# A change to a kernel

A Trainium2 kernel in raw Bass. Each change is traced through the code before it is run; then its result is given, and at the end why.

## The kernel

This version passes the check below. Parts that the changes do not touch are left out, as marked.

~~~python
import concourse.bass as bass
from concourse import mybir
F32, BF16 = mybir.dt.float32, mybir.dt.bfloat16
I32, U32 = mybir.dt.int32, mybir.dt.uint32
ALU, ACT, AX = mybir.AluOpType, mybir.ActivationFunctionType, mybir.AxisListType
P = 128
BIG = 1.0e30
EPS = 1.0e-5
NEG_SLOPE = 0.2
def ceil_div(a, b):
    return -(-a // b)
class Arena:
    def __init__(self, nc, nbytes):
        self.words = nbytes // 4
        self.whole = nc.alloc_sbuf_tensor("arena", [P, self.words], F32)
        self.used = 0
    def take(self, *dims, dtype=F32):
        n = 1
        for d in dims:
            n *= d
        size = 2 if dtype == BF16 else 4
        words = ceil_div(n * size, 4)
        words += words % 2
        assert self.used + words <= self.words, (self.used, words, self.words)
        view = self.whole[:, self.used:self.used + words]
        self.used += words
        if dtype != F32:
            view = view.bitcast(dtype)
        view = view[:, 0:n]
        if len(dims) == 2:
            return view.rearrange("p (a b) -> p a b", a=dims[0])
        if len(dims) == 3:
            return view.rearrange("p (a b c) -> p a b c", a=dims[0], b=dims[1])
        return view
class Own:
    def __init__(self, engine, sem):
        self.engine, self.sem, self.n, self.passed = engine, sem, 0, 0
# ... lines 38 to 41 left out
    def wait(self, n=None):
        n = self.n if n is None else n
        if n > self.passed:
            self.engine.wait_ge(self.sem, n)
            self.passed = n
# ... lines 47 to 53 left out
        self.member, self.groups, self.n, self.prefix = member, groups, n, prefix
# ... lines 55 to 68 left out
def build(nc, dr, out):
    N, D = dr["x"].shape
    E = dr["src"].shape[0]
    H, HD = dr["L0_gnn_al1"].shape
    NT, ET = ceil_div(N, P), ceil_div(E, P)
# ... lines 74 to 76 left out
    K = D // P
    ROW = D + H
    G = 4
# ... lines 80 to 83 left out
    CI = CG * G
    NC = ceil_div(NI, CI)
    RING, LAG = 12, 6
# ... lines 87 to 89 left out
    EX = [dr[n].shape[0] for n in ("L0_ffn_b1p", "L1_ffn_b1")]
    FF = [dr[n].shape[1] for n in ("L0_ffn_b1p", "L1_ffn_b1")]
    NTILES = [(2 * N + e * (P - 1)) // P for e in EX]
# ... lines 93 to 99 left out
    sem = nc.alloc_semaphore
    vo, ao = Own(nc.vector, sem("vector_step")), Own(nc.scalar, sem("scalar_step"))
    bank = [nc.alloc_psum_tensor(f"bank{i}", [P, 512], F32)[:, :] for i in range(8)]
    x = sbuf("x_nodes", [P, NT, D])
    ident = sbuf("ident", [P, P])
# ... lines 105 to 118 left out
    arena = Arena(nc, 171 * 1024)
# ... lines 120 to 132 left out
    gat_base, arena.used = arena.used, arena.used - NT * ROW + NC * (P + 2)
# ... lines 134 to 138 left out
    arena.used = gat_base
# ... lines 140 to 148 left out
    expert_rows = [dram(f"expert_rows{n}", (NTILES[n] * P, D)) for n in range(2)]
    tile_expert = [dram(f"expert_of_tile{n}", (P,), I32) for n in range(2)]
    norm_table = dram("norm_table", (N, D))
    tile_regs_v = [nc.vector.alloc_register(f"node_tile_v{i}") for i in range(G)]
    chunk_regs_v = [nc.vector.alloc_register(f"chunk_tile_v{i}") for i in range(CI)]
    chunk_regs_t = [nc.tensor.alloc_register(f"chunk_tile_t{i}") for i in range(CI)]
# ... lines 155 to 160 stand in the diff
    tile_no = arena.take(ET)[0:1, :]
    before = arena.take(NIC, ET)
    edge_tile = arena.take(NIC)
# ... lines 164 to 194 left out
    def items_gpsimd(g):
        g.memset(ident, 0.0).then_inc(pool_set, 1)
# ... lines 197 to 214 left out
    def items_scalar(a):
        n_pad = ET * P - E
        a.wait_ge(pads, 5)
        for rows, whole, pad in ((src_rows, dr["src"], pad_node), (dst_rows, dr["dst"], pad_far)):
            a.dma_start(rows[0:E].rearrange("(a b) -> a b", a=16),
                        whole.rearrange("(a b) -> a b", a=16)).then_inc(rows_landed, 16)
            a.dma_start(rows[E:ET * P].unsqueeze(0), pad[:, 0:n_pad]).then_inc(rows_landed, 16)
        with nc.allow_non_contiguous_dma(reason="the first dst of each edge tile"):
            a.dma_start(first_i, dr["dst"][0:(ET - 1) * P + 1:P].unsqueeze(0)).then_inc(rows_landed, 16)
    def items_sync(q):
        half = (NT - 1) // 2
        for a, b in ((0, half), (half, NT - 1)):
            q.dma_start(x[:, a:b, :],
                        dr["x"][a * P:b * P, :].rearrange("(t p) d -> p t d", p=P)).then_inc(x_landed, 16)
        q.wait_ge(pads, 1)
        q.dma_start(x[0:LAST, NT - 1, :], dr["x"][(NT - 1) * P:N, :]).then_inc(x_landed, 16)
# ... lines 231 to 234 left out
        q.dma_start(item_tile_row, item_tile[0:NI].unsqueeze(0)).then_inc(item_row_landed, 16)
# ... lines 236 to 241 left out
        q.dma_start(key_stream[0:1].unsqueeze(0), pad_lane[:, 0:1]).then_inc(stream_written, 16)
# ... lines 243 to 248 left out
        for at, first, n in ((1, 1, P), (0, 0, 1), (P + 1, P + 1, 1)):
# ... lines 250 to 254 left out
    def items_tensor(p):
# ... lines 256 to 259 left out
        for c in range(NIC):
            p.transpose(bank[2][:, c * P:(c + 1) * P], local[:, c, :], ident).then_inc(items_psum, 1)
        p.wait_ge(items_ready, SRC_READY)
        for c in range(NIC):
            p.transpose(bank[3][:, c * P:(c + 1) * P], src_f[:, c, :], ident).then_inc(items_psum, 1)
# ... lines 265 to 313 left out
    def masks_vector(v):
# ... lines 315 to 338 left out
        for d in range(2):
            v.tensor_tensor(lane_spread[:, d, :, :], spread(lane_masks[:, d, :], 2, CI),
                            spread(sel_item[:, d, :], 1, NC), ALU.mult).then_inc(masks_ready, 1)
# ... lines 342 to 359 left out
    var_ready = sem("variances_ready")
    root_ready = sem("deviations_ready")
    def ln_stats(v, use, tile_ready):
# ... lines 363 to 369 left out
        v.tensor_scalar(rstd, mean_var[:, :, 1], EPS, None, ALU.add).then_inc(var_ready, 1)
        v.wait_ge(root_ready, use + 1)
        vo(v.reciprocal(rstd, rstd))
        vo.wait()
    def ln_root(a, use):
        a.wait_ge(var_ready, use + 1)
# ... lines 376 to 378 left out
    arena.used = gat_base
# ... lines 380 to 395 left out
    after_work, arena.used = arena.used, work_at
    rows_in = arena.take(4, D)
    rows_T = arena.take(2, K * P)
    feats = arena.take(3, ROW)
    arena.used = max(arena.used, after_work)
# ... lines 401 to 411 left out
    arena.used = ring_at + NT * D
# ... lines 413 to 417 left out
    arena.used = ring_end[0]
# ... lines 419 to 433 left out
    SQ = len(by_source.chunks)
    sort_to_tile, sort_to_row = sort_tile, sort_dst.bitcast(F32)
    arena.used = max(arena.used, ring_end[1])
# ... lines 437 to 548 left out
    def gat_scalar(a, layer):
# ... lines 550 to 560 left out
        for s in range(NG + LAG):
# ... lines 562 to 571 left out
            if s >= LAG:
                g = s - LAG
                n, at = group(g), (g % 3) * G
# ... lines 575 to 583 left out
            if k is not None:
                n, at = chunk(k), (k * CI) % (RING * G)
# ... lines 586 to 679 left out
    def lanes_turn_tensor(p, layer, k):
        n, at = chunk(k), (k * CI) % (RING * G)
# ... lines 682 to 790 left out
    def message_vector(v, layer, g):
        n, at = group(g), (g % RING) * G
# ... lines 793 to 796 left out
    def add_vector(v, layer, g, lo, hi):
# ... lines 798 to 800 left out
        for o in range(lo, min(hi, group(g))):
            i = g * G + o
            r = v.snap(chunk_regs_v[i % CI], min_val=0, max_val=NT - 1)
            at = bass.ds(r * ROW, ROW)
# ... lines 805 to 830 left out
    def carry_vector(v, layer, k):
# ... lines 832 to 845 left out
        for d, row in ((0, now[:, 0:CI]), (1, now[:, CI:2 * CI][:, ::-1])):
            v.tensor_tensor(carry_hot[:, d, :, :], spread(ident[0:H, 0:H], 1, CI), spread(row, 2, H),
                            ALU.mult).then_inc(carry_hot_ready, 1)
# ... lines 849 to 857 left out
    def logit_vector(v, layer, k):
        m, at = chunk(k), (k * CI) % (RING * G)
# ... lines 860 to 885 left out
    bucket_kept = sem("bucket_kept")
    def bucket_product(p, b, q):
        count, bk, cols = b.place(q)
        free = count - len(set(b.banks))
        if free > 0:
            p.wait_ge(bucket_kept, free)
# ... lines 892 to 894 left out
    def bucket_totals(v, b, q):
# ... lines 896 to 898 left out
        v.tensor_copy(b.run.rearrange("p (b g) -> p b g", b=b.n)[:, :, lo:hi],
                      bank[bk][:, 0:cols].rearrange("p (g b) -> p b g", b=b.n)).then_inc(bucket_kept, 1)
    def bucket_scan(v, b):
# ... lines 902 to 906 left out
        v.wait_ge(bucket_kept, b.first + len(b.chunks))
# ... lines 908 to 927 left out
    def bucket_positions(v, b, q, to):
# ... lines 929 to 933 left out
        v.tensor_tensor(w, bank[bk][:, 0:cols].rearrange("p (g b) -> p g b", b=b.n), base,
                        ALU.add).then_inc(bucket_kept, 1)
        v.wait_ge(bucket_kept, count)
# ... lines 937 to 966 left out
    def sort_sync_begin(q):
# ... lines 968 to 970 left out
        for whole, to in ((dr["src"], sort_src), (dr["dst"], sort_dst)):
            q.dma_start(to[:, 0:N_COL - 1],
                        whole[0:FULL].rearrange("(p c) -> p c", p=P)).then_inc(sort_in_landed, 16)
            q.dma_start(to[0:E - FULL, N_COL - 1:N_COL], whole[FULL:E].unsqueeze(1)).then_inc(sort_in_landed, 16)
    def sort_sync_end(q):
# ... lines 976 to 979 left out
        q.dma_start(sorted_tile_row, sorted_tile[0:NI].unsqueeze(0)).then_inc(sorted_row_landed, 16)
# ... lines 981 to 1036 left out
    def expert_space(layer, base, w1):
        m = Place()
        n_exp, F = EX[layer], FF[layer]
        FC = m.FC = F // P
        ntiles = NTILES[layer]
        arena.used = base
        m.w1 = arena.take(n_exp, K, F) if w1 is None else w1
        w2_at = arena.used
        m.w2 = arena.take(n_exp, FC, D)
        w2_end = arena.used
        now_at = arena.used
        m.w1_now = arena.take(2, K, F)
        if layer == 0:
            arena.used = now_at
# ... lines 1051 to 1060 stand in the diff
        m.slot_token = arena.take(MT, dtype=U32)
        work_at = arena.used
        m.rows = arena.take(4, D)
        m.rows_T = arena.take(2, K, 2 * P)
        m.hid_s = arena.take(FC, 2 * P) if layer == 0 else None
        arena.used = w2_at
        m.logits = arena.take(NT, n_exp)
        m.hit = arena.take(2, NT, n_exp)
        m.probs = arena.take(NT, n_exp)
        m.tmp = arena.take(NT, n_exp)
        m.one = arena.take(4, NT)
        member = arena.take(2 * NT, n_exp, dtype=BF16)
        prefix = arena.take(2 * NT * n_exp + 1)
# ... lines 1074 to 1078 left out
        m.bias_r = arena.take(n_exp)
# ... lines 1080 to 1085 left out
        m.member = member
        m.b = Buckets(member, 2 * NT, n_exp, prefix, work, small, (2, 3), 2 * SQ + 2 * layer)
        arena.used = work_at
        m.tin = arena.take(4, D)
        m.tin_T = arena.take(2, K, P)
        m.hid = arena.take(2, FC, P)
        m.tout = arena.take(2, D)
# ... lines 1093 to 1098 stand in the diff
        m.y = arena.take(4, D)
        m.st = arena.take(4, 10)
        return m
    arena.used = 0
    w1_next = arena.take(EX[1], K, FF[1])
# ... lines 1104 to 1119 left out
    spaces = [expert_space(0, 0, None), expert_space(1, after_w1, w1_next)]
# ... lines 1121 to 1123 left out
    bias_landed = sem("expert_biases_landed")
# ... lines 1125 to 1127 left out
    next_landed = sem("next_w1_landed")
    token_landed = [sem(f"token_rows_written{i}") for i in range(4)]
    token_row = sem("token_row_normed")
# ... lines 1131 to 1136 stand in the diff
    pairs_ready = sem("pairs_to_slots")
    tokens_psum = sem("slot_tokens_product")
    slots_ready = sem("slot_tokens_ready")
    tiles_ready = sem("tile_experts_ready")
    tile_row_landed = sem("tile_row_landed")
    shared_row = sem("shared_row_normed")
    shared_turned = sem("shared_row_turned")
# ... lines 1144 to 1151 stand in the diff
    tile_out_landed = [sem(f"expert_tile_out{i}") for i in range(2)]
    tile_out_from = [0, 0]
    tin_psum = sem("expert_tile_turned")
    w1_now_ready = sem("expert_w1_now")
    tin_T_ready = sem("expert_tile_T_ready")
    bcol_ready = sem("expert_bias_now")
    first_psum = sem("expert_hidden_product")
    hid_ready = sem("expert_hidden_ready")
    second_psum = sem("expert_output_product")
    tout_ready = sem("expert_output_ready")
# ... lines 1162 to 1165 left out
    def qi(layer, q):
        return layer * NTILES[0] + q + 1
# ... lines 1168 to 1174 left out
    def hid_value(layer, q, f):
        return layer * NTILES[0] * (FF[0] // P) + q * (FF[layer] // P) + f + 1
    MOE = [("L0_ffn_W1p", "L0_ffn_b1p", "L0_ffn_W2p", "L0_ffn_b2p", "L0_ffn_Wr"),
           ("L1_ffn_w1", "L1_ffn_b1", "L1_ffn_w2", "L1_ffn_b2", "L1_ffn_gate_w")]
    ACTS = (ACT.Gelu, ACT.Relu)
    PAIRS = [list(range(a, min(NT, a + 2))) for a in range(0, NT, 2)]
    N_BIAS = (EX[0] + 3, EX[0] + 3 + EX[1] + 1)
    def experts_sync(q, layer):
        m = spaces[layer]
        n_exp = EX[layer]
        w1, b1, w2, b2, router = (dr[n] for n in MOE[layer])
        if layer == 0:
            q.wait_ge(x_ready, NT)
# ... lines 1188 to 1196 stand in the diff
            if layer == 0:
                q.dma_start(m.b1s, dr["L0_ffn_b1s"].rearrange("(c p) -> p c", p=P)).then_inc(bias_landed, 16)
            for e in range(n_exp):
                q.dma_start(m.b1[:, e, :], b1[e].rearrange("(c p) -> p c", p=P)).then_inc(bias_landed, 16)
        if layer == 0:
            q.dma_start(m.w1s, dr["L0_ffn_W1s"].rearrange("(k p) f -> p k f", p=P)).then_inc(shared_landed, 16)
            q.dma_start(m.w2s, dr["L0_ffn_W2s"].rearrange("(c p) d -> p c d", p=P)).then_inc(shared_landed, 16)
            for e in range(n_exp):
# ... lines 1205 to 1213 left out
        q.dma_start(m.tile_row[:, 0:NTILES[layer]],
                    tile_expert[layer][0:NTILES[layer]].unsqueeze(0)).then_inc(tile_row_landed, 16)
        q.wait_ge(slots_ready, layer + 1)
        q.wait_ge(mask_ready, layer + 1)
        for e in range(n_exp):
            q.dma_start(m.w2[:, e, :, :], w2[e].rearrange("(c p) d -> p c d", p=P)).then_inc(w2_landed, 16)
        for i in range(NTILES[layer]):
            q.wait_ge(tout_ready, qi(layer, i))
            q.dma_start(expert_rows[layer][i * P:(i + 1) * P, :], m.tout[:, i % 2, :]).then_inc(tile_out_landed[i % 2], 16)
    def experts_gpsimd(g, layer):
# ... lines 1224 to 1231 left out
        if layer == 0:
            g.wait_ge(x_shared, NT)
        else:
            g.wait_ge(router_psum, 2 * NT)
        for q in range(NTILES[layer] + 3):
            if q < NTILES[layer]:
                if q >= 4:
                    g.wait_ge(tin_psum, 2 * qi(layer, q - 4))
# ... lines 1240 to 1247 left out
        g.wait_ge(second_psum, qi(layer, NTILES[layer] - 1))
        for q in range(2):
            g.wait_ge(tile_out_landed[q], tile_out_from[q] + 16 * tile_count(layer, NTILES[layer] - 2 + q, 2))
        for i in range(NT + 1):
            if i < NT:
                if i >= 4:
                    g.wait_ge(pair_added, 2 * (layer * NT + i - 3))
                for k in range(2):
                    at = k * NT + i
# ... lines 1257 to 1265 left out
    def experts_scalar(a, layer):
        m = spaces[layer]
        n_exp, FC = EX[layer], m.FC
        ln_root(a, 1 if layer == 0 else 3)
        for j in range(NT):
            n = layer * NT + j + 1
            a.wait_ge(token_turned, 2 * n)
            if j >= 2:
# ... lines 1274 to 1282 stand in the diff
                if c == 0:
                    shared_turn_scalar(a, 0)
                n = len(PAIRS[c]) * P
                for f in range(FC):
                    a.wait_ge(hid_psum, c * FC + f + 1)
                    if c and f == 0:
# ... lines 1289 to 1300 stand in the diff
            a.wait_ge(x_shared, NT)
        else:
            a.wait_ge(router_psum, 2 * NT)
            a.wait_ge(bias_landed, 16 * N_BIAS[1])
        a.wait_ge(tile_row_landed, 32 * (layer + 1))
        bias_scalar(a, layer, 0)
        for q in range(NTILES[layer]):
            if q + 1 < NTILES[layer]:
                bias_scalar(a, layer, q + 1)
            s = q % 2
            a.wait_ge(bcol_ready, qi(layer, q))
            if q >= 2:
                a.wait_ge(second_psum, qi(layer, q - 2))
            for f in range(FC):
                if f % 4 == 0:
                    a.wait_ge(first_psum, first_value(layer, q, f // 4))
                a.activation(m.hid[:, s, f, :], bank[2 + s * 2 + f // 4][:, f % 4 * P:(f % 4 + 1) * P], ACTS[layer],
                             bias=m.bcol[:, s, f:f + 1]).then_inc(hid_ready, 1)
        if layer == 1:
            last_scalar(a)
    def shared_turn_scalar(a, c):
        m = spaces[0]
        for i, j in enumerate(PAIRS[c]):
            a.wait_ge(shared_turned, 2 * (j + 1))
            if c >= 2:
                a.wait_ge(hid_psum, (c - 1) * m.FC)
            a.activation(m.rows_T[:, c % 2, :, i * P:(i + 1) * P],
                         bank[i][:, 0:K * P].rearrange("p (k n) -> p k n", k=K), ACT.Copy).then_inc(shared_T, 1)
    def bias_scalar(a, layer, q):
        m = spaces[layer]
        if q >= 2:
            a.wait_ge(hid_ready, hid_value(layer, q - 2, m.FC - 1))
        a.reg_load(exp_s, m.tile_row[:, q:q + 1])
        r = a.snap(exp_s, min_val=0, max_val=EX[layer] - 1)
        a.activation(m.bcol[:, q % 2, :], m.b1_flat[:, bass.ds(r * m.FC, m.FC)], ACT.Copy).then_inc(bcol_ready, 1)
    def experts_tensor(p, layer):
        m = spaces[layer]
        n_exp, FC = EX[layer], m.FC
        for j in range(NT + 1):
            if j < NT:
# ... lines 1341 to 1344 left out
                for k in range(K):
                    p.transpose(bank[j % 2][:, k * P:(k + 1) * P], m.rows[:, j % 4, k * P:(k + 1) * P],
                                ident).then_inc(token_turned, 1)
            if j:
                i = j - 1
                n = layer * NT + i + 1
                p.wait_ge(token_T, n)
# ... lines 1352 to 1358 stand in the diff
            for c in range(len(PAIRS)):
                shared_tensor(p, c)
            p.wait_ge(x_shared, NT)
        else:
            for step in range(5):
                rank_tensor(p, layer, step)
        p.wait_ge(tile_row_landed, 32 * (layer + 1))
        p.wait_ge(w2_landed, 16 * (EX[0] + layer * EX[1]))
        turn_tensor(p, layer, 0)
        for q in range(NTILES[layer]):
            s = q % 2
            if q + 1 < NTILES[layer]:
                turn_tensor(p, layer, q + 1)
            p.wait_ge(w1_now_ready, qi(layer, q))
            p.wait_ge(tin_T_ready, qi(layer, q))
            for f0 in range(0, FC, 4):
                hb = 2 + s * 2 + f0 // 4
                if q >= 2:
                    p.wait_ge(hid_ready, hid_value(layer, q - 2, min(FC, f0 + 4) - 1))
                for f in range(f0, min(FC, f0 + 4)):
                    for k in range(K):
                        o = p.matmul(bank[hb][:, (f - f0) * P:(f - f0 + 1) * P], m.w1_now[:, s, k, f * P:(f + 1) * P],
                                     m.tin_T[:, s, k, :], start=(k == 0), stop=(k == K - 1))
                o.then_inc(first_psum, 1)
# ... lines 1383 to 1390 stand in the diff
        if step == 0:
            p.wait_ge(mask_ready, layer + 1)
            for q in range(nq):
                bucket_product(p, m.b, q)
        if step == 2:
            for q in range(nq):
                bucket_product(p, m.b, nq + q)
        if step == 4:
            p.wait_ge(pairs_ready, layer + 1)
            for q in range(2 * NT):
                o = p.matmul(bank[4][:, 0:NTILES[layer]], m.to_row[:, q, :], m.to_tile[:, q, :], start=(q == 0),
                             stop=(q == 2 * NT - 1))
            o.then_inc(tokens_psum, 1)
    def shared_tensor(p, c):
        m = spaces[0]
        n_exp, FC = EX[0], m.FC
        half, n = c % 2, len(PAIRS[c]) * P
        if c == 0:
# ... lines 1409 to 1419 stand in the diff
            if c * FC + f >= 4:
                p.wait_ge(hid_s_ready, c * FC + f - 3)
            for k in range(K):
# ... lines 1423 to 1447 stand in the diff
        m = spaces[0]
# ... lines 1449 to 1455 stand in the diff
    def turn_tensor(p, layer, q):
        m = spaces[layer]
        p.wait_ge(tile_in_landed[q % 4], 16 * tile_count(layer, q, 4))
        if q >= 2:
            p.wait_ge(tin_T_ready, qi(layer, q - 2))
        for k in range(K):
            p.transpose(bank[q % 2][:, k * P:(k + 1) * P], m.tin[:, q % 4, k * P:(k + 1) * P],
                        ident).then_inc(tin_psum, 1)
    def second_tensor(p, layer, q):
        m = spaces[layer]
        s = q % 2
        p.wait_ge(hid_ready, hid_value(layer, q, m.FC - 1))
        if q >= 2:
            p.wait_ge(tout_ready, qi(layer, q - 2))
        p.reg_load(exp_t, m.tile_row[:, q:q + 1])
        r = p.snap(exp_t, min_val=0, max_val=EX[layer] - 1)
        for f in range(m.FC):
            o = p.matmul(bank[6 + s][:, 0:D], m.hid[:, s, f, :], m.w2_flat[:, bass.ds(r * (m.FC * D) + f * D, D)],
                         start=(f == 0), stop=(f == m.FC - 1))
        o.then_inc(second_psum, 1)
    def experts_vector(v, layer):
        m = spaces[layer]
        n_exp = EX[layer]
# ... lines 1479 to 1483 left out
        for i in range(NT):
            if i >= 4:
# ... lines 1486 to 1494 stand in the diff
            vo.wait()
        top1, top2, den, s4 = (m.one[:, i, :] for i in range(4))
        def over(row):
            return spread(row, 2, n_exp)
        score = m.logits
        if layer == 0:
            vo(v.tensor_reduce(top1, m.logits, AX.X, ALU.max))
            vo.wait()
            v.tensor_tensor(m.probs, m.logits, over(top1), ALU.subtract).then_inc(probs_in, 1)
            v.wait_ge(probs_out, 1)
            vo(v.tensor_reduce(den, m.probs, AX.X, ALU.add))
# ... lines 1506 to 1512 left out
        for k, best in ((0, top1), (1, top2)):
            from_ = score if k == 0 else m.tmp
            hit = m.hit[:, k, :, :]
            vo(v.tensor_reduce(best, from_, AX.X, ALU.max))
            vo.wait()
            vo(v.tensor_tensor(hit, from_, over(best), ALU.is_lt))
            vo.wait()
            vo(v.scalar_tensor_tensor(hit, hit, float(P), order, ALU.mult, ALU.add))
            vo.wait()
            vo(v.tensor_reduce(s4, hit, AX.X, ALU.min))
            vo.wait()
            vo(v.tensor_tensor(hit, order, over(s4), ALU.is_equal))
            vo.wait()
# ... lines 1526 to 1531 stand in the diff
            vo(v.reciprocal(den, den))
            vo.wait()
            vo(v.tensor_tensor(m.pair_w[:, 0, :], top1, den, ALU.mult))
            vo(v.tensor_tensor(m.pair_w[:, 1, :], top2, den, ALU.mult))
        else:
            v.tensor_tensor(top2, top2, top1, ALU.subtract).then_inc(probs_in, 1)
            v.wait_ge(probs_out, 2)
            vo(v.tensor_scalar(den, top2, 1.0, None, ALU.add))
            vo.wait()
            vo(v.reciprocal(m.pair_w[:, 0, :], den))
            vo.wait()
            vo(v.tensor_tensor(m.pair_w[:, 1, :], top2, m.pair_w[:, 0, :], ALU.mult))
        v.wait_ge(vec_set, 3)
# ... lines 1545 to 1567 stand in the diff
                rank_vector(v, layer, step)
            v.wait_ge(router_psum, 2 * NT)
        for j in range(NT - 4, NT):
            v.wait_ge(token_landed[j % 4], 16 * slot_count(layer, j, 4))
        now_vector(v, layer, 0)
        for q in range(NTILES[layer]):
            if q + 1 < NTILES[layer]:
# ... lines 1575 to 1577 left out
        tout_vector(v, layer, NTILES[layer] - 1)
        if layer == 0:
            v.wait_ge(x_shared, NT)
            for j in range(NT):
                v.wait_ge(picked_landed[j % 4], picked_landed_from[j % 4] + 32 * slot_count(0, j, 4))
                v.scalar_tensor_tensor(x[:, j, :], m.picked[:, j % 4, 0, :], m.pair_w[:, 0, j:j + 1], x[:, j, :],
                                       ALU.mult, ALU.add).then_inc(pair_added, 1)
                v.wait_ge(pair_added, 2 * j + 1)
                v.scalar_tensor_tensor(x[:, j, :], m.picked[:, j % 4, 1, :], m.pair_w[:, 1, j:j + 1], x[:, j, :],
                                       ALU.mult, ALU.add).then_inc(pair_added, 1)
        else:
            last_vector(v)
    def rank_vector(v, layer, step):
        m = spaces[layer]
        b, ntiles = m.b, NTILES[layer]
        s4 = m.one[:, 3, :]
        if step == 0:
            for q in range(len(b.chunks)):
                bucket_totals(v, b, q)
        if step == 1:
            bucket_scan(v, b)
        if step == 2:
            for q in range(len(b.chunks)):
                bucket_positions(v, b, q, m.pos)
        if step == 3:
            vo.wait()
            vo(v.tensor_copy(m.pair_at, m.pos))
            vo(v.tensor_scalar(s4[:, 0:1], valid_row, -1.0, None, ALU.add))
            for k in range(2):
                at = k * NT + NT - 1
                vo.wait()
                vo(v.tensor_tensor(m.pos[:, at:at + 1], m.pos[:, at:at + 1], s4[:, 0:1], ALU.add))
            vo.wait()
            split(v, m.pos, m.pos_i, m.at_tile, m.at_row)
        if step == 4:
            vo.wait()
            vo(v.tensor_tensor(m.to_row, spread(iota, 1, 2 * NT), spread(m.at_row, 2, P), ALU.is_equal))
            vo(v.tensor_tensor(m.to_tile, spread(iota[:, 0:ntiles], 1, 2 * NT), spread(m.at_tile, 2, ntiles),
                               ALU.is_equal))
            for k in range(2):
                vo(v.tensor_scalar(m.token[:, k, :], iota[:, 0:NT], float(P), iota_item[:, 0:1], ALU.mult, ALU.add))
            vo.wait()
            v.tensor_tensor(m.to_tile, m.to_tile, spread(m.token.rearrange("p k j -> p (k j)"), 2, ntiles),
                            ALU.mult).then_inc(pairs_ready, 1)
        if step == 5:
            v.wait_ge(tokens_psum, layer + 1)
# ... lines 1624 to 1629 stand in the diff
            s = (c % 2) * 2 + i
            if c == 0:
                for old in range(NT - 4, NT):
                    if old % 4 == s:
                        v.wait_ge(token_landed[s], 16 * slot_count(0, old, 4))
            if c >= 2:
                v.wait_ge(shared_turned, 2 * (PAIRS[c - 2][i] + 1))
            elif c == 1:
                v.wait_ge(token_landed[s], 16 * slot_count(0, max(o for o in range(NT) if o % 4 == s), 4))
            ln_row(v, m.rows[:, s, :], j).then_inc(shared_row, 1)
    def now_vector(v, layer, q):
        m = spaces[layer]
        s, KF = q % 2, K * FF[layer]
        if q == 0:
            if layer == 0:
                v.wait_ge(w1_landed, 16 * EX[0])
            else:
                v.wait_ge(next_landed, 16 * EX[1])
# ... lines 1648 to 1650 left out
        v.reg_load(exp_v, m.tile_row[:, q:q + 1])
        r = v.snap(exp_v, min_val=0, max_val=EX[layer] - 1)
        v.tensor_copy(m.w1_now[:, s, :, :].rearrange("p k f -> p (k f)"),
                      m.w1_flat[:, bass.ds(r * KF, KF)]).then_inc(w1_now_ready, 1)
        v.wait_ge(tin_psum, 2 * qi(layer, q))
        v.tensor_copy(m.tin_T[:, s, :, :],
                      bank[s][:, 0:K * P].rearrange("p (k n) -> p k n", k=K)).then_inc(tin_T_ready, 1)
    def tout_vector(v, layer, q):
        m = spaces[layer]
        s = q % 2
# ... lines 1661 to 1667 stand in the diff
    wT_ready = sem("mean_weights_T_ready")
    sd_ready = sem("sorted_dst_ready")
    ring_ones = sem("mean_ring_ones")
# ... lines 1671 to 1684 left out
    def mean_sync(q):
        q.wait_ge(pair_added, 2 * NT)
        sorted_back_sync(q)
        for n, name in ((0, "L1_gnn_W1"), (1, "L1_gnn_W2")):
            q.dma_start(wa[:, n, :, :], dr[name].rearrange("(o p) i -> p o i", p=P)).then_inc(mean_w_landed, 16)
        for n, name in ((0, "L1_gnn_b1"), (1, "L1_gnn_b2")):
            q.dma_start(b12[:, n, :], dr[name].partition_broadcast(P)).then_inc(mean_w_landed, 16)
        for n, name in ((0, "L1_ffn_gamma"), (1, "L1_ffn_beta")):
            q.dma_start(gamma_beta[:, n, :], dr[name].partition_broadcast(P)).then_inc(mean_w_landed, 16)
# ... lines 1694 to 1697 left out
        for e in range(EX[1]):
            q.dma_start(w1_next[:, e, :, :],
                        dr["L1_ffn_w1"][e].rearrange("(k p) f -> p k f", p=P)).then_inc(next_landed, 16)
# ... lines 1701 to 1714 left out
    def mean_scalar(a):
        ln_root(a, 2)
        for j in range(2 * NT):
# ... lines 1718 to 1720 left out
            a.activation(n_T[:, j % 2, :], bank[j % 2][:, 0:K * P], ACT.Copy).then_inc(turned_T, 1)
    def turn_mean_tensor(p, j, rows):
        if j >= 2:
            p.wait_ge(turned_T, j - 1)
        for k in range(K):
            p.transpose(bank[j % 2][:, k * P:(k + 1) * P], rows[:, k * P:(k + 1) * P], ident).then_inc(turned_psum, 1)
    def product_tensor(p, j):
        which = j // NT
# ... lines 1729 to 1737 left out
    def mean_tensor(p):
        for n in range(2):
# ... lines 1740 to 1742 left out
            for o in range(K):
                for i in range(K):
                    p.transpose(bank[4 + n][:, (i * K + o) * P:(i * K + o + 1) * P], wa[:, n, o, i * P:(i + 1) * P],
                                ident).then_inc(wT_psum, 1)
# ... lines 1747 to 1770 left out
    def mean_vector(v):
# ... lines 1772 to 1800 left out
        for g in range(NG):
# ... lines 1802 to 1821 left out
            for k in range(n):
                i = g * G + k
                r = v.snap(tile_regs_v[k], min_val=0, max_val=NT - 1)
                at = bass.ds(r * (D + 2), D + 2)
# ... lines 1826 to 1835 left out
        for i in range(NT + 2):
            if i < NT:
                if i >= 4:
                    v.wait_ge(turned_psum, 2 * (NT + i - 3))
                v.tensor_scalar(means[:, i % 4, :], sums[:, i, 0:D], r_cnt[:, i:i + 1], None,
                                ALU.mult).then_inc(mean_row, 1)
# ... lines 1842 to 1857 left out
    def gamma_gpsimd(g, j):
        y = spaces[1].y[:, j % 4, :]
        g.wait_ge(scaled_in, j + 1)
        g.tensor_tensor(y, y, gamma_beta[:, 0, :], ALU.mult).then_inc(scaled, 1)
    def last_sync(q):
        m = spaces[1]
        q.wait_ge(second_psum, qi(1, NTILES[1] - 1))
        q.wait_ge(tile_out_landed[0], tile_out_from[0] + 16 * tile_count(1, NTILES[1] - 2, 2))
        q.wait_ge(tile_out_landed[1], tile_out_from[1] + 16 * tile_count(1, NTILES[1] - 1, 2))
        for j in range(NT + 3):
# ... lines 1868 to 1872 left out
            if j >= 3:
                i = j - 3
                n = rows_of(i)
# ... lines 1876 to 1911 stand in the diff
            if j >= 2:
                i = j - 2
                v.wait_ge(scaled, i + 1)
                v.wait_ge(beta_added, i + 1)
                v.tensor_tensor(x[:, i, :], x[:, i, :], m.y[:, i % 4, :], ALU.add).then_inc(y_free, 1)
            if 1 <= j <= NT:
                i = j - 1
                y, st = m.y[:, i % 4, :], m.st[:, i % 4, :]
                v.wait_ge(root_ready, 4 + i + 1)
                vo(v.reciprocal(st[:, 8:9], st[:, 8:9]))
                vo.wait()
                v.tensor_scalar(y, y, st[:, 6:7], st[:, 8:9], ALU.subtract, ALU.mult).then_inc(scaled_in, 1)
# ... lines 1924 to 1932 stand in the diff
                                           ALU.add).then_inc(pair_added, 1)
                    v.wait_ge(pair_added, 2 * (NT + j) + k + 1)
                vo(v.bn_stats(st[:, 0:6], y))
                vo.wait()
                vo(v.bn_aggr(st[:, 6:8], st[:, 0:6]))
                vo.wait()
                v.tensor_scalar(st[:, 8:9], st[:, 7:8], EPS, None, ALU.add).then_inc(var_ready, 1)
    def x_back_sync(q):
        q.wait_ge(sort_ready, SORT_PLACES)
        q.dma_start(x[:, 0:NT - 1, :],
                    dr["x"][0:(NT - 1) * P, :].rearrange("(t p) d -> p t d", p=P)).then_inc(x_back_landed, 16)
        q.dma_start(x[0:LAST, NT - 1, :], dr["x"][(NT - 1) * P:N, :]).then_inc(x_back_landed, 16)
# ... lines 1945 to 2014 left out
~~~

## The check

Each version is built for the chip and then run in the instruction-level simulator with its race detector on. The run must end, and the outputs must be finite and agree with the reference within bounds. A version can fail by a data race, a semaphore race, a deadlock, NaN or inf, wrong values, a read of memory that it has not written, or a refusal by the build. The simulator fills memory that was never written with NaN and refuses most reads of bytes that still belong to an earlier tile. The race detector takes semaphore waits and drains, with what follows from them, as order. Queue order serves between TensorE's matmuls and transposes, except in the row-tile case below; on another engine it does not order a compute instruction's write after an earlier compute instruction's read, whatever the distance. It also counts as data races, when nothing orders them, two engines on one PSUM bank and 32-partition quadrant, reads included; two matmuls from different row tiles of one tiling mode into one bank and quadrant; and two Pool instructions in which different Q7 cores both read or both write the same 16 partitions, the cores being counted from each operand's start partition. A wait on an engine's compute instruction covers its earlier compute instructions. Most reads of SBUF or PSUM bytes last written under another tensor's name are refused, padding included.

## Change 1, to the kernel above

~~~diff
--- before.py
+++ after.py
@@ -155,6 +155,7 @@
     exp_v = nc.vector.alloc_register("expert_first")
     exp_t = nc.tensor.alloc_register("expert_second")
     exp_s = nc.scalar.alloc_register("expert_bias")
+    exp_o = nc.vector.alloc_register("expert_output")
     pad_node, pad_far, pad_key = (arena.take(P, dtype=d)[0:1, :] for d in (I32, I32, F32))
     first_i = arena.take(ET, dtype=I32)[0:1, :]
     first_f = arena.take(ET)[0:1, :]
@@ -1051,10 +1052,9 @@
             m.w1s, m.w2s = arena.take(K, F), arena.take(FC, D)
             m.b1s = arena.take(FC)
         m.b1 = arena.take(n_exp, FC)
-        m.b2 = arena.take(D)
+        m.b2 = arena.take(n_exp, D)
+        m.b2s = arena.take(D) if layer == 0 else None
         m.wr = arena.take(K, n_exp)
-        m.mask = arena.take(NT, n_exp + 1)
-        m.mask_T = arena.take(2, P)
         m.pair_w = arena.take(2, NT)
         m.pair_at = arena.take(2 * NT, dtype=U32)
         m.tile_row = arena.take(MT, dtype=I32)[0:1, :]
@@ -1093,6 +1093,7 @@
         m.bcol = arena.take(2, FC)
         m.w1_flat = m.w1.rearrange("p e k f -> p (e k f)")
         m.w2_flat = m.w2.rearrange("p e c d -> p (e c d)")
+        m.b2_flat = m.b2.rearrange("p e d -> p (e d)")
         m.b1_flat = m.b1.rearrange("p e c -> p (e c)")
         arena.used = base
         m.picked = arena.take(4, 2, D)
@@ -1131,6 +1132,7 @@
     token_turned = sem("token_row_turned")
     token_T = sem("token_row_T_ready")
     router_psum = sem("router_product")
+    logits_kept = sem("router_scores")
     probs_in = sem("scores_for_exp")
     probs_out = sem("scores_exp")
     mask_ready = sem("mask_ready")
@@ -1144,8 +1146,6 @@
     shared_T = sem("shared_row_T_ready")
     hid_psum = sem("shared_hidden_product")
     hid_s_ready = sem("shared_hidden_ready")
-    mask_psum = sem("mask_turned")
-    mask_T_ready = sem("mask_T_ready")
     y_psum = sem("shared_output_product")
     x_shared = sem("shared_added")
     tile_in_landed = [sem(f"expert_tile_in{i}") for i in range(4)]
@@ -1188,9 +1188,9 @@
         else:
             q.wait_ge(x_graph, 3 * NT)
         q.dma_start(m.wr, router.rearrange("(k p) e -> p k e", p=P)).then_inc(router_landed, 16)
-        q.dma_start(m.b2[0:n_exp, :], b2).then_inc(bias_landed, 16)
+        q.dma_start(m.b2_flat, b2.rearrange("e d -> (e d)").partition_broadcast(P)).then_inc(bias_landed, 16)
         if layer == 0:
-            q.dma_start(m.b2[n_exp:n_exp + 1, :], dr["L0_ffn_b2s"].unsqueeze(0)).then_inc(bias_landed, 16)
+            q.dma_start(m.b2s, dr["L0_ffn_b2s"].partition_broadcast(P)).then_inc(bias_landed, 16)
         else:
             q.dma_start(m.bias_r, dr["L1_ffn_gate_b"].partition_broadcast(P)).then_inc(router_landed, 16)
         with nc.allow_non_contiguous_dma(reason="the first biases, one column per 128 units"):
@@ -1274,9 +1274,9 @@
                 a.wait_ge(router_psum, n - 2)
             a.activation(m.rows_T[:, j % 2, :, 0:P], bank[j % 2][:, 0:K * P].rearrange("p (k n) -> p k n", k=K),
                          ACT.Copy).then_inc(token_T, 1)
-        a.wait_ge(probs_in, layer + 1)
-        at = m.probs if layer == 0 else m.one[:, 1, :]
-        a.activation(at, at, ACT.Exp).then_inc(probs_out, 1)
+        if layer == 1:
+            a.wait_ge(probs_in, 2)
+            a.activation(m.one[:, 1, :], m.one[:, 1, :], ACT.Exp).then_inc(probs_out, 1)
         if layer == 0:
             a.wait_ge(bias_landed, 16 * N_BIAS[0])
             for c in range(len(PAIRS)):
@@ -1289,12 +1289,9 @@
                         a.wait_ge(y_psum, PAIRS[c - 1][-1] + 1)
                     a.activation(m.hid_s[:, f, 0:n], bank[2 + f % 4][:, 0:n], ACTS[0],
                                  bias=m.b1s[:, f:f + 1]).then_inc(hid_s_ready, 1)
-                for i, j in enumerate(PAIRS[c]):
-                    a.wait_ge(mask_psum, j + 1)
-                    if j >= 2:
-                        a.wait_ge(y_psum, j - 1)
-                    a.activation(m.mask_T[0:n_exp + 1, i, :], bank[i][0:n_exp + 1, 0:P],
-                                 ACT.Copy).then_inc(mask_T_ready, 1)
+                    if c == 0 and f == 1:
+                        a.wait_ge(probs_in, 1)
+                        a.activation(m.probs, m.probs, ACT.Exp).then_inc(probs_out, 1)
                 if c + 1 < len(PAIRS):
                     shared_turn_scalar(a, c + 1)
             a.wait_ge(y_psum, NT)
@@ -1352,7 +1349,7 @@
                 if i == 0:
                     p.wait_ge(router_landed, 16 + 32 * layer)
                 for k in range(K):
-                    o = p.matmul(bank[2][:, i * n_exp:(i + 1) * n_exp], m.rows_T[:, i % 2, k, 0:P], m.wr[:, k, :],
+                    o = p.matmul(bank[7][:, i * n_exp:(i + 1) * n_exp], m.rows_T[:, i % 2, k, 0:P], m.wr[:, k, :],
                                  start=(k == 0), stop=(k == K - 1))
                 o.then_inc(router_psum, 1)
         if layer == 0:
@@ -1383,8 +1380,6 @@
             if q:
                 second_tensor(p, layer, q - 1)
         second_tensor(p, layer, NTILES[layer] - 1)
-        if layer == 1:
-            last_tensor(p)
     def rank_tensor(p, layer, step):
         m = spaces[layer]
         nq = len(m.b.chunks)
@@ -1409,11 +1404,9 @@
             shared_turn_tensor(p, 0)
             p.wait_ge(shared_landed, 32)
         p.wait_ge(shared_T, PAIRS[c][-1] + 1)
-        if c == 0:
-            p.wait_ge(mask_ready, 1)
-        if c in (1, 3):
-            p.wait_ge(bucket_kept, 2 * SQ + (1 if c == 1 else 2))
-        if c == 6:
+        if c in (3, 5):
+            p.wait_ge(bucket_kept, 2 * SQ + (1 if c == 3 else 2))
+        if c == 8:
             p.wait_ge(slots_ready, 1)
         for f in range(FC):
             hb = 2 + f % 4
@@ -1423,25 +1416,19 @@
                 o = p.matmul(bank[hb][:, 0:n], m.w1s[:, k, f * P:(f + 1) * P], m.rows_T[:, half, k, 0:n],
                              start=(k == 0), stop=(k == K - 1))
             o.then_inc(hid_psum, 1)
-        for i, j in enumerate(PAIRS[c]):
-            p.wait_ge(mask_ready, 1)
-            p.wait_ge(shared_T, j + 1)
-            p.transpose(bank[i][0:n_exp + 1, 0:P], m.mask[:, j, :], ident).then_inc(mask_psum, 1)
         if c + 1 < len(PAIRS):
             shared_turn_tensor(p, c + 1)
-        if c in (0, 2, 5):
+        if c in (2, 4, 7):
             p.wait_ge(hid_s_ready, (c + 1) * FC)
-            rank_tensor(p, 0, {0: 0, 2: 2, 5: 4}[c])
+            rank_tensor(p, 0, {2: 0, 4: 2, 7: 4}[c])
         for i, j in enumerate(PAIRS[c]):
-            p.wait_ge(mask_T_ready, j + 1)
-            if c == 0:
-                p.wait_ge(bias_landed, 16 * N_BIAS[0])
+            if j == 1:
+                p.wait_ge(logits_kept, 1)
             if j >= 2:
                 p.wait_ge(x_shared, j - 1)
-            p.matmul(bank[6 + i][:, 0:D], m.mask_T[0:n_exp + 1, i, :], m.b2[0:n_exp + 1, :], start=True, stop=False)
             for f in range(FC):
                 p.wait_ge(hid_s_ready, c * FC + f + 1)
-                o = p.matmul(bank[6 + i][:, 0:D], m.hid_s[:, f, i * P:(i + 1) * P], m.w2s[:, f, :], start=False,
+                o = p.matmul(bank[6 + i][:, 0:D], m.hid_s[:, f, i * P:(i + 1) * P], m.w2s[:, f, :], start=(f == 0),
                              stop=(f == FC - 1))
             o.then_inc(y_psum, 1)
     def shared_turn_tensor(p, c):
@@ -1449,7 +1436,7 @@
         for i, j in enumerate(PAIRS[c]):
             p.wait_ge(shared_row, j + 1)
             if c:
-                p.wait_ge(mask_T_ready, PAIRS[c - 1][min(i, len(PAIRS[c - 1]) - 1)] + 1)
+                p.wait_ge(shared_T, PAIRS[c - 1][min(i, len(PAIRS[c - 1]) - 1)] + 1)
             for k in range(K):
                 p.transpose(bank[i][:, k * P:(k + 1) * P], m.rows[:, (c % 2) * 2 + i, k * P:(k + 1) * P],
                             ident).then_inc(shared_turned, 1)
@@ -1486,9 +1473,14 @@
                 v.wait_ge(token_turned, 2 * (layer * NT + i - 3))
                 v.wait_ge(token_landed[i % 4], 16 * slot_count(layer, i - 4, 4))
             ln_row(v, m.rows[:, i % 4, :], i).then_inc(token_row, 1)
+        if layer == 0:
+            v.wait_ge(token_turned, 2 * NT)
+            shared_turn_vector(v, 0)
+            shared_turn_vector(v, 1)
         v.wait_ge(router_psum, (layer + 1) * NT)
-        vo(v.tensor_copy(m.logits, bank[2][:, 0:NT * n_exp].rearrange("p (j e) -> p j e", e=n_exp)))
-        vo.wait()
+        v.tensor_copy(m.logits, bank[7][:, 0:NT * n_exp].rearrange("p (j e) -> p j e",
+                                                                   e=n_exp)).then_inc(logits_kept, 1)
+        v.wait_ge(logits_kept, layer + 1)
         if layer == 1:
             v.wait_ge(router_landed, 48)
             vo(v.tensor_tensor(m.logits, m.logits, spread(m.bias_r, 1, NT), ALU.add))
@@ -1526,6 +1518,8 @@
             if k == 0:
                 vo(v.scalar_tensor_tensor(m.tmp, hit, -BIG, score, ALU.mult, ALU.add))
                 vo.wait()
+                if layer == 0:
+                    shared_add_vector(v, 0)
         if layer == 0:
             vo(v.tensor_tensor(den, top1, top2, ALU.add))
             vo.wait()
@@ -1545,23 +1539,15 @@
         for k in range(2):
             vo(v.tensor_scalar(m.hit[:, k, NT - 1, :], m.hit[:, k, NT - 1, :], valid_row, None, ALU.mult))
         vo.wait()
-        vo(v.tensor_copy(m.member, m.hit.rearrange("p k j e -> p (k j) e")))
-        vo(v.memset(m.mask, 1.0))
-        vo.wait()
-        for k in range(2):
-            vo(v.tensor_tensor(m.hit[:, k, :, :], m.hit[:, k, :, :], over(m.pair_w[:, k, :]), ALU.mult))
-        vo.wait()
-        v.tensor_tensor(m.mask[:, :, 0:n_exp], m.hit[:, 0, :, :], m.hit[:, 1, :, :], ALU.add).then_inc(mask_ready, 1)
+        v.tensor_copy(m.member, m.hit.rearrange("p k j e -> p (k j) e")).then_inc(mask_ready, 1)
         if layer == 0:
             for c in range(len(PAIRS)):
-                if c == 0:
-                    shared_turn_vector(v, 0)
-                if c + 1 < len(PAIRS):
+                if c and c + 1 < len(PAIRS):
                     shared_turn_vector(v, c + 1)
-                rank_vector(v, 0, c)
-                for i, j in enumerate(PAIRS[c]):
-                    v.wait_ge(y_psum, j + 1)
-                    v.tensor_tensor(x[:, j, :], x[:, j, :], bank[6 + i][:, 0:D], ALU.add).then_inc(x_shared, 1)
+                if 2 <= c <= 8:
+                    rank_vector(v, 0, c - 2)
+                if c:
+                    shared_add_vector(v, c)
             v.wait_ge(y_psum, NT)
         else:
             for step in range(7):
@@ -1624,6 +1610,15 @@
             v.tensor_copy(m.slot_token[:, 0:ntiles], bank[4][:, 0:ntiles]).then_inc(slots_ready, 1)
         if step == 6:
             bucket_tiles(v, b, ntiles, m.compare, m.tiles_f, m.tiles_i).then_inc(tiles_ready, 1)
+    def shared_add_vector(v, c):
+        m = spaces[0]
+        if c == 0:
+            v.wait_ge(bias_landed, 16 * N_BIAS[0])
+        for i, j in enumerate(PAIRS[c]):
+            v.wait_ge(y_psum, j + 1)
+            vo(v.tensor_tensor(x[:, j, :], x[:, j, :], bank[6 + i][:, 0:D], ALU.add))
+            vo.wait()
+            v.tensor_tensor(x[:, j, :], x[:, j, :], m.b2s, ALU.add).then_inc(x_shared, 1)
     def shared_turn_vector(v, c):
         m = spaces[0]
         for i, j in enumerate(PAIRS[c]):
@@ -1661,7 +1656,12 @@
         v.wait_ge(second_psum, qi(layer, q))
         if q >= 2:
             v.wait_ge(tile_out_landed[s], tile_out_from[s] + 16 * tile_count(layer, q - 2, 2))
-        v.tensor_copy(m.tout[:, s, :], bank[6 + s][:, 0:D]).then_inc(tout_ready, 1)
+        if q == 0:
+            v.wait_ge(bias_landed, 16 * N_BIAS[layer])
+        v.reg_load(exp_o, m.tile_row[:, q:q + 1])
+        r = v.snap(exp_o, min_val=0, max_val=EX[layer] - 1)
+        v.tensor_tensor(m.tout[:, s, :], bank[6 + s][:, 0:D], m.b2_flat[:, bass.ds(r * D, D)],
+                        ALU.add).then_inc(tout_ready, 1)
     mean_w_landed = sem("mean_weights_landed")
     b12_ready = sem("mean_bias_ready")
     wT_psum = sem("mean_weights_turned")
@@ -1876,36 +1876,11 @@
                 q.wait_ge(y_free, i + 1)
                 q.dma_start(out[i * P:i * P + n, :], x[0:n, i, :]).then_inc(out_landed, 16)
         q.wait_ge(out_landed, 16 * NT)
-    def last_tensor(p):
-        m = spaces[1]
-        n_exp = EX[1]
-        p.wait_ge(tin_T_ready, qi(1, NTILES[1] - 1))
-        p.wait_ge(hid_ready, hid_value(1, NTILES[1] - 1, m.FC - 1))
-        p.wait_ge(bias_landed, 16 * N_BIAS[1])
-        for j in range(NT):
-            b_ = j % 2
-            if j >= 2:
-                p.wait_ge(mask_T_ready, NT + j - 1)
-            p.transpose(bank[b_][0:n_exp, 0:P], m.mask[:, j, 0:n_exp], ident).then_inc(mask_psum, 1)
-            p.wait_ge(mask_T_ready, NT + j + 1)
-            if j >= 2:
-                p.wait_ge(x_shared, NT + j - 1)
-            p.matmul(bank[2 + b_][:, 0:D], m.mask_T[0:n_exp, b_, :], m.b2[0:n_exp, :], start=True,
-                     stop=True).then_inc(y_psum, 1)
     def last_scalar(a):
         m = spaces[1]
-        n_exp = EX[1]
-        for j in range(NT + 1):
-            if j < NT:
-                a.wait_ge(mask_psum, NT + j + 1)
-                if j >= 2:
-                    a.wait_ge(y_psum, NT + j - 1)
-                a.activation(m.mask_T[0:n_exp, j % 2, :], bank[j % 2][0:n_exp, 0:P],
-                             ACT.Copy).then_inc(mask_T_ready, 1)
-            if j:
-                i = j - 1
-                a.wait_ge(var_ready, 4 + i + 1)
-                a.activation(m.st[:, i % 4, 8:9], m.st[:, i % 4, 8:9], ACT.Sqrt).then_inc(root_ready, 1)
+        for i in range(NT):
+            a.wait_ge(var_ready, 4 + i + 1)
+            a.activation(m.st[:, i % 4, 8:9], m.st[:, i % 4, 8:9], ACT.Sqrt).then_inc(root_ready, 1)
     def last_vector(v):
         m = spaces[1]
         for j in range(NT + 2):
@@ -1924,9 +1899,6 @@
             if j < NT:
                 y, st = m.y[:, j % 4, :], m.st[:, j % 4, :]
                 v.wait_ge(y_landed[j % 4], y_landed_from[j % 4] + 16 * (j // 4 + 1))
-                v.wait_ge(y_psum, NT + j + 1)
-                v.tensor_tensor(y, y, bank[2 + j % 2][:, 0:D], ALU.add).then_inc(x_shared, 1)
-                v.wait_ge(x_shared, NT + j + 1)
                 v.wait_ge(picked_landed[j % 4], picked_landed_from[j % 4] + 32 * slot_count(1, j, 4))
                 for k in range(2):
                     v.scalar_tensor_tensor(y, m.picked[:, j % 4, k, :], m.pair_w[:, k, j:j + 1], y, ALU.mult,
~~~

### Trace

1. Diff in order.
 - Register `exp_o` on the Vector engine.
 - `m.b2` grows from D to n_exp×D words. `m.b2s` is new for layer 0. `m.mask` and `m.mask_T` go. `b2_flat` is a view.
 - Semaphore `logits_kept` is new. `mask_psum` and `mask_T_ready` go.
 - `experts_sync`: both b2 loads become partition broadcasts.
 - `experts_scalar`: layer 0's Exp moves into the shared loop at c=0, f=1; the mask turns go.
 - Router products move from bank 2 to bank 7.
 - `shared_tensor`: `mask_ready` wait removed; rank steps move from c=0,2,5 to 2,4,7; their waits from 1,3,6 to 3,5,8; bias matmul removed; `start=(f == 0)`.
 - `shared_turn_tensor` waits on `shared_T`.
 - `experts_vector`: turns 0 and 1 before the logits copy; `shared_add_vector(v, 0)` in the top-two loop; masked products removed; rank steps at c-2.
 - `tout_vector` adds the expert bias. `last_tensor`, and the mask parts of `last_scalar` and `last_vector`, go.

2. Bias counts and shapes. Layer 0 issues b2, b2s, b1s and EX[0] rows: EX[0]+3 DMAs. Layer 1 adds 1+EX[1]. `N_BIAS = (EX[0] + 3, EX[0] + 3 + EX[1] + 1)` agrees. `b2_flat` is [P, n_exp·D] against a flat source broadcast over P, so the shapes match. All 128 partitions are written before any read, since the vector waits for `16 * N_BIAS` in `shared_add_vector(0)` and in tout q=0.

3. Does the space still fit? Layer 0 gains n_exp·D words and loses NT·(n_exp+1)+2·P words. `EX`, `NT` and several `take` lines are not printed, so no total can be formed. This stays a residual risk.

4. `token_turned` reaches 2 per row, so K=2 and D=256. Is early `shared_turn_vector(v, 0)` safe for `m.rows`? Slots 0 and 1 were read by TensorE transposes, closed by `v.wait_ge(token_turned, 2 * NT)`. They were also read by DMAs, closed by the `token_landed[s]` waits for the last four rows. Turn 1 uses slots 2 and 3 and takes the `elif c == 1` wait for the greatest matching row. Turn 2 reuses slot 0 after `shared_turned` 2.

5. Banks 0 and 1. The shared transposes of c=0 follow `token_T` = NT in the token loop, so the scalar's reads are done. For c=1 they wait on `shared_T` 1 and 2, the scalar reads of bank 0 and bank 1. The removed mask turns were the only other use between. For c=2 the waits are `shared_T` 3 and 4.

6. `rows_T`. The scalar formerly passed `probs_in` before overwriting `rows_T[:, 0]`, and that wait implied all router products. Without it, is the write after those reads? `a.wait_ge(shared_turned, 2 * (j + 1))` waits on transposes issued after the last router matmul, and the check's rule says such a wait covers earlier TensorE instructions. For c=2, `hid_psum` ≥ FC covers the hidden products of c=0.

7. Bank 7. Router groups use separate columns and each closes before the next opens. The Trainium skill's PSUM page says `first_mm` clears bits, not data, so finished logits survive. The vector copies after `router_psum` NT. The first other writer is y for j=1, held by `p.wait_ge(logits_kept, 1)`. For j=0, bank 6 differs. Earlier bank-7 readers on vector or scalar precede `token_row`/`token_T`, which TensorE waited for. In layer 1, q=1's second product follows the `mask_ready` 2 wait in rank step 0, after the copy.

8. Possible cycle at Exp. TensorE c=0 needs `shared_row` 2 and `shared_T` 2; the vector gives the rows before it needs scores. The scalar handles f=0 and f=1, which need `hid_psum` 1 and 2, then waits `probs_in` 1. The vector reaches that after `router_psum` NT and the copy. If FC≥5, TensorE at f=4 wants only `hid_s_ready` 1. Exp raises `probs_out` to 1 and both go on. This needs FC≥2; FF is not printed, though banks `2 + f % 4` suggest more than one block.

9. `shared_add_vector(v, 0)`. It wants `y_psum` 1 and 2. TensorE first does turn 1, needing `shared_row` 3 and 4, already given by the early turn 1. Then y j=0 and j=1 need `hid_s_ready` FC, from a scalar no longer blocked. The y of j=2 and 3 wait for `x_shared` 1 and 2, which this call gives. No cycle.

10. Order inside the add. The first add reads PSUM and writes x; `vo.wait()` precedes the second, closing the read after write. Its increment covers the bank read, so `x_shared` j-1 frees the bank for j. The ln reads of x[:, j] precede `shared_row`, then the transposes, then `y_psum` j+1, so they are ordered before the write. One `x_shared` per row gives NT.

11. Middle trip, c=2. The vector does turn 3, rank step 0, add 2. TensorE does hidden 2, turn 3 (`shared_row` 7, 8), waits `hid_s_ready` 3·FC, then the bucket product on banks 2/3. The scalar at c=2 waits `y_psum` 4, issued at TensorE c=1 after `x_shared` 2. Progress holds. c=3 waits `bucket_kept` 2·SQ+1, raised by vector step 0. Step 2 meets at c=4, and c=5 waits +2.

12. Last rank steps. Vector step 4 at c=6 raises `pairs_ready`; TensorE c=7 uses it on bank 4; vector c=7 step 5 raises `slots_ready`; TensorE c=8 waits; step 6 runs at vector c=8. This needs at least nine pairs, NT≥17. Would NT be smaller? N is not printed. The bound `2 <= c <= 8` only fits a longer list, but does not prove it. Were it short, `tiles_ready` would never rise and the kernel would hang.

13. `mask_ready` now sits on the copy into `member`. The w2 load overwrites the score area; its wait covers every earlier vector read of hit and one. Step 3's use of s4 precedes `slots_ready`, also awaited. The removed products had no other printed reader. `vo.wait()` stands before the copy.

14. `tout_vector`. One PSUM and one SBUF input, legal on the Vector engine. The `tile_row` load follows the same vector load in `now_vector`. b2 lies after `w1_now`'s 4F words: w1s (2F), w2s (2F) and b1s fill at least that in layer 0. The later `picked`/y loads at the base wait for `tile_out_landed` of the last tiles, so b2 is no longer read by then. Values: each slot gets its expert's bias, then the pair weight multiplies both, equal to the old weighted sum; b2s enters once, as the old column of ones did.

15. Last phase. y arrives by DMA, `y_landed` is awaited, then two in-place additions with `pair_added` waits. No printed waiter needs `x_shared`, `y_psum` or mask semaphores past NT. Scalar Sqrt follows `var_ready` 4+i+1, from the vector's row i. `probs_in` 2 still gates layer 1's Exp.

16. Weighing. No printed line yields a fault. The riskiest new access is the y product into bank 7 beside the logits copy, closed by `p.wait_ge(logits_kept, 1)`. What remains is the unseen sizes: arena room for the wider b2, and nine pairs for the shifted rank steps. The forecast is a pass.

Verdict before the run: it passes the check (chance of passing: 78 in 100).

### Result

The version passed the check. It also gave the right result on a Trainium2 chip.

## Why change 1 passed

A near version failed with a data race:

~~~text
RaceCondition: Single-core race (core 0)
WRITE(arena) without proper synchronization with prior op READ(arena) which is PE instruction #2409, but this WRITE is only synchronized with PE instructions through #2406.
Prior Instruction I-44563 :  PE Matmult wait:S[token_row_T_ready]>=20 out=[dt.float32@bank1_set:[[512, 128], [1, 128]]] in=[dt.float32@ident_set:[[128, 128], [1, 128]], dt.float32@arena_set+39740:[[43776, 128], [1, 128]]] start_tensor_calc=True stop_tensor_calc=True is_transpose=True tile_size=(128, 128) tile_position=(0, 0)  update:S[token_row_turned]++1
[cut]
~~~

From that version to this one:

~~~diff
--- before.py
+++ after.py
@@ -1475,4 +1475,5 @@
             ln_row(v, m.rows[:, i % 4, :], i).then_inc(token_row, 1)
         if layer == 0:
+            v.wait_ge(token_turned, 2 * NT)
             shared_turn_vector(v, 0)
             shared_turn_vector(v, 1)
~~~

The place most easily broken is the early `shared_turn_vector(v, 0)`. It makes the Vector engine rewrite `m.rows` slots that TensorE transposes read in the token loop. In the earlier kernel the shared rows came after `v.wait_ge(router_psum, (layer + 1) * NT)`. The final router product is issued after the token transposes, so that wait covered them. The change moves turns 0 and 1 ahead of it.

The last trip of the token loop waits only for `token_turned` 2·(NT−4), so the reads of the last four rows stay open. `v.wait_ge(token_turned, 2 * NT)` closes them, since each row gives two increments. The `token_landed` waits cover the DMAs that write the rows out, not TensorE.

The near version lacks only that line. Its message shows PE #2409, a transpose into `bank1` reading `arena`, with the write synchronized only through #2406. The writer is not named; it is likely `ln_row` of an early shared turn into an `m.rows` slot. The rule that a wait on an engine's compute instruction covers its earlier compute instructions comes from the check's text. That a cross-engine dependency needs a semaphore agrees with the Trainium skill's architecture overview, which calls unsynced concurrent access to the same memory a real hazard. The near version on a chip: not run.

The trace in hindsight. The forecast was right. Step 4 decided it: it asked whether the early turn is safe for `m.rows` and closed it with the line the near version lacks. 

Step 16 names bank 7 as the riskiest new access; the near run shows trouble at the rows instead, which step 4 had already covered.

Steps 3, 8 and 12 left sizes open, and step 7 leaned on left-out waits before the router products. The pass settles for this build that the arena fits and that the Exp placement and shifted rank steps complete. The message's wait for `token_row_T_ready` 20, likely in layer 0, also implies NT of at least 20, so at least ten pairs against the nine needed.

To carry over. When a buffer's refill is moved ahead of a wait, list every engine whose reads that wait covered; a wait on the DMAs that read the slot does not cover the TensorE transposes of the same slot.
